# A change to a kernel

A Trainium2 kernel in Tile for eight cores. Each change is traced through the code before it is run; then its result is given, and at the end why.

## The inputs

From the reference program:

~~~python
kernel_name = 'mk_seq_preln_d1_jaxref_r8_90b794'
~~~

The reference program's inputs, by name, type and shape, before any split over the cores:

~~~text
L0_attn_x: bfloat16 [4, 1024, 128]
L0_attn_wq: bfloat16 [128, 128]
L0_attn_w_down: bfloat16 [128, 64]
L0_attn_wk_up: bfloat16 [64, 128]
L0_attn_wv_up: bfloat16 [64, 128]
L0_attn_wo: bfloat16 [128, 128]
L0_ffn_gate_w: bfloat16 [8, 128]
L0_ffn_gate_k: bfloat16 [8, 128, 512]
L0_ffn_up_k: bfloat16 [8, 128, 512]
L0_ffn_down_k: bfloat16 [8, 512, 128]
L0_ffn_sh_gate: bfloat16 [128, 256]
L0_ffn_sh_up: bfloat16 [128, 256]
L0_ffn_sh_down: bfloat16 [256, 128]
~~~

## The kernel

This version passes the check below. Parts that the changes do not touch are left out, as marked.

~~~python
import numpy as np
import ml_dtypes
from contextlib import ExitStack
from concourse import mybir, bass
BF = mybir.dt.bfloat16
F32 = mybir.dt.float32
I32 = mybir.dt.int32
ACT = mybir.ActivationFunctionType
ALU = mybir.AluOpType
AX = mybir.AxisListType
B, T, E, H, D = 4, 1024, 128, 16, 8
NE, F, FS = 8, 512, 256
EPS = 1e-5
SCALE = float(1.0 / np.sqrt(D))
SAFE = 70.0
def _guard_tabs():
    e = np.arange(128)
    hb = (e[:, None] // 8 == e[None, :] // 8).astype(np.float32)
    q, key = np.arange(128)[:, None], np.arange(256)[None, :]
    nm = np.where(key // 32 <= q // 16, 0.0, -1e30)
    return np.concatenate([hb, nm, np.ones((128, 1))], axis=1).astype(np.float32)
def input_shard_spec():
    return {"L0_attn_x": (("core_a", "core_b"), None, None)}
def _rope():
    inv = 1.0 / 10000.0 ** (np.arange(0, D, 2, dtype=np.float32) / D)
    ang = np.outer(np.arange(T, dtype=np.float32), inv)
    e = np.arange(E)
    cos = np.cos(ang)[:, (e % D) // 2].T
    sin = np.sin(ang)[:, (e % D) // 2].T * np.where(e % 2 == 0, -1.0, 1.0)[:, None]
    return np.stack([cos, sin], axis=1).astype(ml_dtypes.bfloat16)
def _consts():
    c = np.zeros((128, 320), np.float32)
    c[:, 0:128] = np.eye(128)
    key, q = np.arange(128)[:, None], np.arange(64)[None, :]
    c[:, 128:192] = (key // 32) <= (q // 16)
    c[:, 192:256] = c[:, 128:192]
    for h in range(16):
        c[8 * h:8 * h + 8, 256 + h] = 1.0
    return c.astype(ml_dtypes.bfloat16)
def kernel(tc, ins, outs):
    nc = tc.nc
    x, out = ins["L0_attn_x"], outs[0]
    wq, wd = ins["L0_attn_wq"], ins["L0_attn_w_down"]
    wk, wv, wo = ins["L0_attn_wk_up"], ins["L0_attn_wv_up"], ins["L0_attn_wo"]
    gw, gk, uk, dk = ins["L0_ffn_gate_w"], ins["L0_ffn_gate_k"], ins["L0_ffn_up_k"], ins["L0_ffn_down_k"]
    sg, su, sd = ins["L0_ffn_sh_gate"], ins["L0_ffn_sh_up"], ins["L0_ffn_sh_down"]
    ropek_d = nc.inline_tensor(_rope(), name="ropek_tab")
    cst_d = nc.inline_tensor(_consts(), name="cst_tab")
    gt_d = nc.inline_tensor(_guard_tabs(), name="guard_tab")
    id32_d = nc.inline_tensor(np.eye(128, dtype=np.float32), name="id32_tab")
    with tc.sbuf_pool(name="w", bufs=1) as W, tc.sbuf_pool(name="wk", bufs=2) as K, \
            tc.psum_pool(name="ps", bufs=1) as PS, ExitStack() as stack:
        PA = stack.enter_context(tc.psum_pool(name="pa", bufs=1))
        def ps2(name, dtype=F32, shape=None):
            return PA.tile(shape or [128, 1024], dtype, tag="s", bufs=2, name=name)
        def psp(name, dtype=F32, shape=None):
            return PA.tile(shape or [128, 512], dtype, tag="p", bufs=1, name=name)
        def pst(name, dtype=F32, shape=None):
            return PS.tile(shape or [128, 512], dtype, tag="t", bufs=1, name=name)
        epst = W.tile([128, 1], F32, name="epst")
        nc.vector.memset(epst[:], EPS)
        zt = W.tile([128, 512], BF, name="zt")
        nc.vector.memset(zt[:], 0.0)
        wsq = W.tile([128, 1], F32, name="wsq")
        s2_pe = nc.tensor.snap((nc.tensor.partition_id() & 1) * 2)
        s2_dv = nc.vector.snap((nc.vector.partition_id() & 1) * 2)
        xt = W.tile([128, 2, 4, E], BF, name="xt")
        xr = x[0].rearrange("(hh p i) e -> hh p (i e)", i=4, hh=2)
        nc.sync.dma_start(out=xt[:, 0].rearrange("p i e -> p (i e)"), in_=xr[0])
        cst = W.tile([128, 320], BF, name="cst")
        nc.scalar.dma_start(out=cst[:], in_=cst_d[:])
        wd_s = W.tile([E, 64], BF, name="wd_s")
        nc.scalar.dma_start(out=wd_s[:], in_=wd[:])
        nc.sync.dma_start(out=xt[:, 1].rearrange("p i e -> p (i e)"), in_=xr[1])
        wkv_s = W.tile([64, 2, E], BF, name="wkv_s")
        nc.sync.dma_start(out=wkv_s[:, 0], in_=wk[:])
        nc.sync.dma_start(out=wkv_s[:, 1], in_=wv[:])
        nc.scalar.activation(wsq[:], epst[:], ACT.Sqrt, bias=epst[:])
        wq2 = W.tile([E, 2, E], BF, name="wq2")
        nc.sync.dma_start(out=wq2[:, 0], in_=wq[:])
        ropek = W.tile([128, 2, T], BF, name="ropek")
        nc.sync.dma_start(out=ropek[:, :, 0:512], in_=ropek_d[:, :, 0:512])
        nc.sync.dma_start(out=ropek[:, :, 512:], in_=ropek_d[:, :, 512:])
        ropeq = ropek[:].rearrange("e a (r i) -> e a r i", i=4)
        wo_s = W.tile([E, E], BF, name="wo_s")
        nc.sync.dma_start(out=wo_s[:], in_=wo[:])
        id32 = W.tile([128, 128], F32, name="id32")
        nc.sync.dma_start(out=id32[:], in_=id32_d[:])
        gtab = W.tile([128, 385], F32, name="gtab")
        nc.sync.dma_start(out=gtab[:], in_=gt_d[:])
        gw_s = W.tile([NE, E], BF, name="gw_s")
        nc.sync.dma_start(out=gw_s[:], in_=gw[:])
        sgu_s = W.tile([E, 2, FS], BF, name="sgu_s")
        nc.sync.dma_start(out=sgu_s[:, 0], in_=sg[:])
        nc.sync.dma_start(out=sgu_s[:, 1], in_=su[:])
        sd_s = W.tile([128, 2, E], BF, name="sd_s")
        nc.sync.dma_start(out=sd_s[:], in_=sd[:].rearrange("(p c) d -> p c d", c=2))
        gk_s = W.tile([E, NE, F], BF, name="gk_s")
        uk_s = W.tile([E, NE, F], BF, name="uk_s")
        dk_s = W.tile([128, NE, 4, E], BF, name="dk_s")
        for e0 in range(0, NE, 4):
            nc.sync.dma_start(out=gk_s[:, e0:e0 + 4], in_=gk[e0:e0 + 4].rearrange("n d f -> d n f"))
            nc.sync.dma_start(out=uk_s[:, e0:e0 + 4], in_=uk[e0:e0 + 4].rearrange("n d f -> d n f"))
            nc.sync.dma_start(out=dk_s[:, e0:e0 + 4], in_=dk[e0:e0 + 4].rearrange("n (p c) d -> p n c d", c=4))
        ident = cst[:, 0:128]
        dmask = cst[:, 128:256]
        hm = W.tile([128, H], F32, name="hm")
        nc.gpsimd.tensor_copy(out=hm[:], in_=cst[:, 256:272])
        va = W.tile([128, 8, H, 9], BF, name="va")
        nc.gpsimd.memset(va[:, :, :, 8:9], 1.0)
        warm = ps2("warm")
        nc.tensor.matmul(warm[:, 0:256], lhsT=zt[:, 0:128], rhs=zt[:, bass.ds(s2_pe, 256)], start=True, stop=True)
        for m in range(2):
            nc.tensor.matmul(warm[:, 512 * m:512 * m + 512], lhsT=zt[:, 0:128], rhs=zt[:], start=True, stop=True)
        wdv = W.tile([128, 1], BF, name="wdv")
        nc.vector.tensor_copy(out=wdv[:], in_=zt[:, bass.ds(s2_dv, 1)])
        def swap_pairs(eng, dst, src):
            d3 = dst.rearrange("k (n two) -> k n two", two=2)
            s3 = src.rearrange("k (n two) -> k n two", two=2)
            for a in range(2):
                if eng is nc.scalar:
                    eng.copy(out=d3[:, :, a], in_=s3[:, :, 1 - a])
                else:
                    eng.tensor_copy(out=d3[:, :, a], in_=s3[:, :, 1 - a])
        swap_pairs(nc.gpsimd, wq2[:, 1], wq2[:, 0])
        mv = W.tile([128, 2, 4, 2], F32, name="mv")
        rs = W.tile([128, 2, 4], F32, name="rs")
        xn = W.tile([128, 2, 4, E], BF, name="xn")
        xnT = W.tile([E, 256, 4], BF, name="xnT")
        xnf = xnT[:].rearrange("e p i -> e (p i)")
        wex = W.tile([128, 1], F32, name="wex")
        st = W.tile([128, 2, 4, 6], F32, name="st")
        def bn_stats(hh, i):
            nc.vector.bn_stats(out=st[:, hh, i], in_=xt[:, hh, i])
        def bn_aggr(hh):
            for i in range(4):
                nc.vector.bn_aggr(out=mv[:, hh, i], in_=st[:, hh, i])
        nb1 = W.tile([128, 2], F32, name="nb1")
        def ln1_norm(hh, i, eng):
            rsc = rs[:, hh, i:i + 1]
            if eng is nc.scalar:
                eng.activation(xn[:, hh, i], xt[:, hh, i], ACT.Identity, scale=rsc, bias=nb1[:, i:i + 1])
            else:
                eng.tensor_scalar(out=xn[:, hh, i], in0=xt[:, hh, i], scalar1=mv[:, hh, i, 0:1], scalar2=rsc,
                                  op0=ALU.subtract, op1=ALU.mult)
        def ln1_transpose(hh, g, ps):
            pt = ps("pt", BF, [128, 1024])
            ptv = pt[:, 0:256].rearrange("e (i p) -> e i p", i=2)
            for i in range(2):
                nc.tensor.transpose(ptv[:, i], xn[:, hh, 2 * g + i], ident)
            return ptv
        def ln1_evac(hh, g, ptv, eng):
            xh = xnf[:, 512 * hh:512 * hh + 512].rearrange("e (p i) -> e p i", i=4)[:, :, 2 * g:2 * g + 2]
            if eng is nc.scalar:
                eng.copy(out=xh, in_=ptv.rearrange("e i p -> e p i"))
            else:
                eng.tensor_copy(out=xh, in_=ptv.rearrange("e i p -> e p i"))
        qm = W.tile([128, 2, H, 256], BF, name="qm")
        qT = W.tile([128, 512], BF, name="qT")
        kT = W.tile([128, T], BF, name="kT")
        def proj_q_mm(hf, ps):
            q_ps = ps("q_ps")
            for a in range(2):
                nc.tensor.matmul(q_ps[:, 256 * a:256 * a + 256], lhsT=wq2[:, a],
                                 rhs=xnT[:, 128 * hf:128 * hf + 128, bass.ds(s2_pe, 2)], start=True, stop=True)
            return q_ps
        def proj_q_mult(hf, q_ps):
            tmp = K.tile([128, 2, 256], BF, name="rtmp")
            nc.vector.tensor_tensor(out=tmp[:].rearrange("e a (r j) -> e a r j", j=2),
                                    in0=q_ps[:, 0:512].rearrange("e (a r j) -> e a r j", a=2, j=2),
                                    in1=ropeq[:, :, 128 * hf:128 * hf + 128, bass.ds(s2_dv, 2)], op=ALU.mult)
            return tmp
        def proj_q_add(hf, tmp):
            nc.vector.tensor_tensor(out=qT[:, 256 * hf:256 * hf + 256], in0=tmp[:, 0], in1=tmp[:, 1], op=ALU.add)
        def proj_q(hf, ps):
            proj_q_add(hf, proj_q_mult(hf, proj_q_mm(hf, ps)))
        def mask_q(hf, h, eng):
            dst, src, sc = qm[:, hf, h], qT[:, 256 * hf:256 * hf + 256], hm[:, h:h + 1]
            if eng is nc.scalar:
                nc.scalar.activation(dst, src, ACT.Copy, scale=sc)
            else:
                eng.tensor_scalar_mul(dst, src, sc)
        def proj_k_mm(lo, n, ps):
            k_ps = ps("k_ps")
            for a in range(2):
                nc.tensor.matmul(k_ps[:, n * a:n * a + n], lhsT=wk2[:, a], rhs=xnf[:, lo:lo + n], start=True, stop=True)
            return k_ps
        def proj_k_mult(lo, n, k_ps):
            tmp = K.tile([128, 2, n], BF, name=f"rtmp{n}")
            nc.vector.tensor_tensor(out=tmp[:], in0=k_ps[:, 0:2 * n].rearrange("e (a n) -> e a n", a=2),
                                    in1=ropek[:, :, lo:lo + n], op=ALU.mult)
            return tmp
        def proj_k_add(lo, n, tmp):
            nc.vector.tensor_tensor(out=kT[:, lo:lo + n], in0=tmp[:, 0], in1=tmp[:, 1], op=ALU.add)
        def proj_k(lo, n, ps):
            proj_k_add(lo, n, proj_k_mult(lo, n, proj_k_mm(lo, n, ps)))
        def proj_v(c, ps):
            v_ps = ps("v_ps")
            for t in (2 * c, 2 * c + 1):
                nc.tensor.matmul(v_ps[:, 128 * (t % 2):128 * (t % 2) + 128], lhsT=xnf[:, 128 * t:128 * t + 128], rhs=wvc[:],
                                 start=True, stop=True)
            nc.vector.tensor_copy(out=va[:, 2 * c:2 * c + 2, :, 0:8],
                                  in_=v_ps[:, 0:256].rearrange("k (t h d) -> k t h d", t=2, d=8))
        def emit_scores(hf, o_ps, pieces):
# ... lines 205 to 215 left out
            p_sb = K.tile([128, 2, 512], BF, name="p_sb", bufs=8)
            nc.scalar.activation(p_sb[:, :, 0:off], s_ps[:].rearrange("k (b n) -> k b n", b=2)[:, :, 0:off], ACT.Exp, scale=SCALE)
            def mask():
                dst = [(o, n) for (pair, t, o, q0, n) in locs if t >= 4 * hf]
                if dst:
# ... lines 221 to 223 left out
                    else:
                        step = dst[1][0] - dst[0][0]
                        assert all(o == step * k for k, (o, n) in enumerate(dst))
                        pd = p_sb[:].rearrange("k b (c n) -> k b c n", n=step)[:, :, 0:len(dst), 0:64]
                        md = dmask[:, 0:64]
                    sh = [128, 2, pd.shape[2], pd.shape[3]]
                    nc.vector.tensor_tensor(out=pd, in0=pd, in1=md.unsqueeze(1).unsqueeze(1).to_broadcast(sh), op=ALU.mult)
            def av():
                todo = []
                for (pair, t, o, q0, n) in locs:
                    for b in range(2):
                        for m in range(2):
                            c0 = 128 * m - q0
                            if c0 <= -128:
                                continue
                            lo = max(c0, 0)
                            todo.append((lo - c0, m, 2 * pair + b, b, o + lo, t))
                todo.sort(key=lambda z: -z[0])
                return [lambda a=a: one(*a) for a in todo]
            def one(p0, m, h, b, lo, t):
                nc.tensor.matmul(o_ps[p0:128, 144 * m + 9 * h:144 * m + 9 * h + 9], lhsT=p_sb[:, b, lo:lo + 128 - p0],
                                 rhs=va[:, t, h], start=False, stop=False, skip_group_check=True)
            return mask, av
        gT = W.tile([E, NE], F32, name="gT")
        x2bs, xcs = {}, {}
        top2 = W.tile([128, 2, 8], F32, name="top2")
        nc.gpsimd.memset(top2[:], 3e38)
        mhalf = W.tile([128, 2], F32, name="mhalf")
        nc.gpsimd.memset(mhalf[:], -0.5)
        memo = {}
        def wt(shape, dtype, name):
            if name not in memo:
                memo[name] = W.tile(shape, dtype, name=name)
            return memo[name]
        def transition(hf, o_ps, mk_y, redo=False):
            cpy = (lambda o, i: nc.scalar.copy(out=o, in_=i)) if hf else (lambda o, i: nc.vector.tensor_copy(out=o, in_=i))
            an = wt([128, 2, H, D], BF, name=f"an{hf}")
            if not redo:
                ov = o_ps[:, 0:288].rearrange("p (m h n) -> p m h n", m=2, n=9)
                rden = wt([128, 2, H], F32, name=f"rden{hf}")
                for m in range(2):
                    nc.vector.reciprocal(rden[:, m], ov[:, m, :, 8])
                for m in range(2):
                    nc.vector.tensor_tensor(out=an[:, m], in0=ov[:, m, :, 0:8], in1=rden[:, m].unsqueeze(2).to_broadcast([128, H, D]), op=ALU.mult)
            yield
            aT_ps = pst("aT_ps", BF, [128, 1024])
            for m in range(2):
# ... lines 271 to 306 left out
            for j in range(2):
                nc.tensor.transpose(x2_ps[:, 128 * j:128 * j + 128], xn2[:, j], id32[:])
            x2f = wt([E, 256], F32, name=f"x2f{hf}")
            x2b = wt([E, 256], BF, name=f"x2b{hf}")
            yield
            cpy(x2f[:], x2_ps[:, 0:256])
            cpy(x2b[:], x2_ps[:, 0:256])
            yield
            lg_ps = pst("lg_ps")
            for j in range(2):
                nc.tensor.matmul(lg_ps[:, NE * j:NE * j + NE], lhsT=x2f[:, 128 * j:128 * j + 128], rhs=gT[:], start=True, stop=True)
            lg = lg_ps[:, 0:16].rearrange("p (j n) -> p j n", j=2)
            yield
            top = wt([128, 2, 8], F32, name=f"top{hf}")
            for j in range(2):
                nc.vector.max(out=top[:, j], in_=lg[:, j])
            z = wt([128, 2, NE], F32, name=f"z{hf}")
            th = wt([128, 2, NE], F32, name=f"th{hf}")
            ex = wt([128, 2, NE], F32, name=f"ex{hf}")
            nc.vector.tensor_tensor(out=z[:], in0=top[:, :, 0:1].to_broadcast([128, 2, NE]), in1=lg, op=ALU.subtract)
            pick = wt([128, 2, NE], F32, name=f"pick{hf}")
            nc.vector.tensor_copy(out=top2[:, :, 0:2], in_=top[:, :, 0:2])
            for j in range(2):
                nc.vector.match_replace(out=pick[:, j], in_to_replace=top2[:, j], in_values=lg[:, j], imm_value=3e38)
            yield
            nc.scalar.activation(th[:], z[:], ACT.Tanh, scale=0.5)
            num = wt([128, 2, NE], F32, name=f"num{hf}")
            nc.gpsimd.tensor_scalar_add(z[:], th[:], 1.0)
            nc.gpsimd.tensor_scalar(out=num[:], in0=th[:], scalar1=-1.0, scalar2=1.0, op0=ALU.mult, op1=ALU.add)
            nc.gpsimd.tensor_scalar(out=pick[:], in0=pick[:], scalar1=1e38, scalar2=None, op0=ALU.is_ge)
            yield
            nc.vector.reciprocal(z[:], z[:])
            nc.gpsimd.tensor_tensor(out=ex[:], in0=num[:], in1=z[:], op=ALU.mult)
            nc.gpsimd.tensor_tensor(out=pick[:], in0=pick[:], in1=ex[:], op=ALU.mult)
            yield
            den = wt([128, 2], F32, name=f"den{hf}")
            nc.vector.reduce_sum(out=den[:], in_=ex[:], axis=AX.X)
            nc.vector.reciprocal(den[:], den[:])
            cw = wt([128, 2, NE], BF, name=f"cw{hf}")
            nc.gpsimd.tensor_tensor(out=cw[:], in0=pick[:], in1=den[:].unsqueeze(2).to_broadcast([128, 2, NE]), op=ALU.mult)
            xc = wt([E, NE, 256], BF, name=f"xc{hf}")
            xnb = wt([128, 2, E], BF, name=f"xnb{hf}")
            (nc.vector if redo else nc.gpsimd).tensor_copy(out=xnb[:], in_=xn2[:])
            dg = wt([128, 2, NE, 128], BF, name=f"dg{hf}")
            def diag(g, j, eng=nc.gpsimd):
                eng.tensor_tensor(out=dg[:, j, 4 * g:4 * g + 4], in0=ident.unsqueeze(1).to_broadcast([128, 4, 128]),
                                  in1=cw[:, j, 4 * g:4 * g + 4].unsqueeze(2).to_broadcast([128, 4, 128]), op=ALU.mult)
            x2bs[hf], xcs[hf] = x2b, xc
            for g in range(2):
                for j in range(1 if hf else 2):
                    diag(g, j)
            if hf:
                yield
                diag(0, 1, nc.vector)
                yield
                diag(1, 1, nc.vector)
            for n in range(0, NE, 2):
                yield
                xc_ps = pst("xc_ps")
                for n1 in range(2):
                    for j in range(2):
                        nc.tensor.matmul(xc_ps[:, 256 * n1 + 128 * j:256 * n1 + 128 * j + 128], lhsT=xnb[:, j], rhs=dg[:, j, n + n1],
                                         start=True, stop=True)
                yield
                cpy(xc[:, n:n + 2].rearrange("e n t -> e (n t)"), xc_ps[:])
        class Pair:
            def __init__(self, y_ps, ws, x2, ux, split):
                self.y, self.ws, self.x2, self.ux, self.split = y_ps, ws, x2, ux, split
                self.sl = K.tile([128, 512], BF, name="sl", bufs=3)
                self.a = K.tile([128, 512], BF, name="a", bufs=4)
            def tile(self, name):
                return PF.tile([128, 512], F32, tag="f", bufs=5, name=name)
            def mm(self, ps, k, w, rhs):
                nc.tensor.matmul(ps[:, 256 * k:256 * k + 256], lhsT=w, rhs=rhs, start=True, stop=True)
            def first(self):
                self.p0 = self.tile("f0")
                (g0, u0, _), (g1, u1, _) = self.ws
                self.mm(self.p0, 0, g0, self.x2)
                self.mm(self.p0, 1, *((u0, self.ux) if self.split else (g1, self.x2)))
            def second(self):
                self.p1 = self.tile("f1")
                (g0, u0, _), (g1, u1, _) = self.ws
                self.mm(self.p1, 0, *((g1, self.x2) if self.split else (u0, self.ux)))
                self.mm(self.p1, 1, u1, self.ux)
            def silu(self):
                if self.split:
                    for k, ps in enumerate((self.p0, self.p1)):
                        nc.scalar.activation(self.sl[:, 256 * k:256 * k + 256], ps[:, 0:256], ACT.Silu)
                else:
                    nc.scalar.activation(self.sl[:], self.p0[:], ACT.Silu)
            def mult(self):
                if self.split:
                    for k, ps in enumerate((self.p0, self.p1)):
                        c = slice(256 * k, 256 * k + 256)
                        nc.vector.tensor_tensor(out=self.a[:, c], in0=ps[:, 256:512], in1=self.sl[:, c], op=ALU.mult)
                else:
                    nc.vector.tensor_tensor(out=self.a[:], in0=self.p1[:], in1=self.sl[:], op=ALU.mult)
            def down(self, k):
                for j in range(2):
                    nc.tensor.matmul(self.y[:, 128 * j:128 * j + 128], lhsT=self.a[:, 256 * k + 128 * j:256 * k + 128 * j + 128],
                                     rhs=self.ws[k][2], start=False, stop=False, skip_group_check=True)
        sgv = sgu_s[:].rearrange("d g (p c) -> d g c p", c=2)
        gkv = gk_s[:].rearrange("d n (p c) -> d n c p", c=4)
        ukv = uk_s[:].rearrange("d n (p c) -> d n c p", c=4)
        NB = 2 + 4 * NE
        LAG = 6
        def pair(hf, p):
            x2b, xc = x2bs[hf], xcs[hf]
            if p == 0:
                return Pair(ys[hf], [(sgv[:, 0, c], sgv[:, 1, c], sd_s[:, c]) for c in range(2)], x2b[:], x2b[:], False)
            n, c0 = divmod(2 * p - 2, 4)
            ws = [(gkv[:, n, c], ukv[:, n, c], dk_s[:, n, c]) for c in (c0, c0 + 1)]
            return Pair(ys[hf], ws, x2b[:], xc[:, n], hf == 1 and 2 * p + 2 == NB)
        def ffn(hook):
            ps = []
            for i in range(2 * NB + LAG):
                p, k = divmod(i, 2)
                if p < NB:
                    if k == 0:
                        ps.append(pair(p // (NB // 2), p % (NB // 2)))
                        ps[p].first()
                    else:
                        ps[p].second()
                if k == 0 and 0 <= p - 1 < NB:
                    ps[p - 1].silu()
                if k == 1 and 0 <= p - 1 < NB:
                    ps[p - 1].mult()
                if i >= LAG:
                    ps[(i - LAG) // 2].down(k)
                if i in (NB + LAG + 2, 2 * NB + LAG - 1):
                    send(i // NB - 1, ys[i // NB - 1])
                hook(i)
        ovw = out[:].rearrange("b (hf p s j) e -> hf p b (s j e)", hf=2, p=128, s=2)
        def send(hf, y_ps):
            mine = W.tile([128, 256], BF, name=f"mine{hf}")
            every = W.tile([128, 8, 256], BF, name=f"every{hf}")
            nc.vector.tensor_copy(out=mine[:], in_=y_ps[:, 0:256])
            with tc.collective(replica_groups=[list(range(8))], shared_outs=[every[:]], sems=1) as cc:
                (recv,) = cc.sems
                cc.remote_dma_broadcast_einops(every[:], mine[:], remote_sem=recv, repeat="R p f -> S p R f")
                cc.wait_inc(recv, 16, acquire=[every[:]])
            ev = every[:].rearrange("p (b s) f -> p b (s f)", s=2)
            for b in range(2):
                eng = nc.scalar if (hf == 1 and b == 1) else nc.sync
                eng.dma_start(out=ovw[hf][:, 2 * b:2 * b + 2], in_=ev[:, 2 * b:2 * b + 2])
        def masks(hf, lo, hi, eng=nc.vector):
            if eng is nc.gpsimd:
                sh = [128, hi - lo, 256]
                eng.tensor_tensor(out=qm[:, hf, lo:hi], in0=qT[:, 256 * hf:256 * hf + 256].unsqueeze(1).to_broadcast(sh),
                                  in1=cst[:, 256 + lo:256 + hi].unsqueeze(2).to_broadcast(sh), op=ALU.mult)
                return
            for h in range(lo, hi):
                mask_q(hf, h, eng)
        MANUAL = {mybir.EngineType.PE, mybir.EngineType.DVE, mybir.EngineType.Activation}
        oB = PS.tile([128, 512], F32, tag="o", bufs=1, name="oB")
        oA = PS.tile([128, 512], F32, tag="y", bufs=1, name="oA")
        def keep_warm(n):
            for _ in range(n):
                nc.tensor.matmul(oA[:, 0:128], lhsT=zt[:, 0:128], rhs=zt[:, 0:128], start=True, stop=True, skip_group_check=True)
        with tc.manual_schedule(engines=MANUAL):
# ... lines 467 to 473 left out
            wdT = W.tile([64, E], BF, name="wdT")
            sd = W.tile([128, 2, 4], F32, name="sd")
# ... lines 476 to 481 left out
            wk2 = W.tile([E, 2, E], BF, name="wk2")
            wvc = W.tile([E, E], BF, name="wvc")
# ... lines 484 to 516 left out
        ys = {}
        def mk_y(hf, tag):
            def f():
                if hf not in ys:
                    ys[hf] = PS.tile([128, 512], F32, tag=tag, bufs=1, name=f"y{hf}")
                return ys[hf]
            return f
        mxq = W.tile([128, 1], F32, name="mxq")
        mxk = W.tile([128, 2], F32, name="mxk")
        gfl = W.tile([128, 2], F32, name="gfl")
        cnt = W.tile([1, 1], I32, name="cnt")
        def absmax(dst, src):
            nc.vector.tensor_reduce(out=dst, in_=src, axis=AX.X, op=ALU.max, apply_absolute_value=True)
        def guard_bound():
            absmax(mxk[:, 1:2], kT[:, 512:1024])
            nc.vector.tensor_tensor(out=mxk[:, 0:1], in0=mxk[:, 0:1], in1=mxk[:, 1:2], op=ALU.max)
            nc.vector.tensor_tensor(out=gfl[:, 0:1], in0=mxk[:, 0:1], in1=mxq[:], op=ALU.mult)
            yield
            b_ps = psp("b_ps")
            nc.tensor.matmul(b_ps[:, 0:1], lhsT=gtab[:, 0:128], rhs=gfl[:, 0:1], start=True, stop=True)
            nc.vector.tensor_scalar(out=gfl[:, 1:2], in0=b_ps[:, 0:1], scalar1=SCALE, scalar2=SAFE, op0=ALU.mult, op1=ALU.is_le)
            yield
            c_ps = psp("c_ps")
            nc.tensor.matmul(c_ps[0:1, 0:1], lhsT=gfl[:, 1:2], rhs=gtab[:, 384:385], start=True, stop=True)
            nc.vector.tensor_copy(out=cnt[:], in_=c_ps[0:1, 0:1])
        def safe_head(h):
            o_ps = psp("so_ps")
            sv = K.tile([128, 1024], F32, name="sv", bufs=1)
            sp = K.tile([128, 1024], BF, name="sp", bufs=1)
            pT = K.tile([128, 1024], BF, name="pT", bufs=1)
            mx = K.tile([128, 4], F32, name="smx", bufs=1)
            rd = K.tile([128, 4], F32, name="srd", bufs=1)
# ... lines 549 to 571 left out
            for u in range(2):
                nc.vector.tensor_scalar_mul(memo["an0"][:, u, bass.ds(h, 1)], ov[:, u:u + 1, 0:8], rd[:, u:u + 1])
            oav = oA[:, 0:288].rearrange("p (m h n) -> p m h n", m=2, n=9)
            for m in range(2):
                nc.vector.tensor_copy(out=oav[:, m, bass.ds(h, 1)], in_=ov[:, 2 + m:3 + m])
        engs = mybir.ALL_ENGINES
        trB = transition(0, oB, mk_y(0, "o"))
        gb = guard_bound()
        tiles = [(0, oB, [(2 * g, 0), (2 * g + 1, 0)]) for g in range(4)]
        tiles += [(0, oB, [(2 * g, 3), (2 * g, 1), (2 * g + 1, 3), (2 * g + 1, 1)]) for g in range(4)]
        tiles += [(0, oB, [(4 * g + k, 2) for k in range(4)]) for g in range(2)]
        NT0 = len(tiles)
        tiles += [(1, oA, [(p, 0), (p, 1)]) for p in range(8)] + [(1, oA, [(p, 2), (p, 3)]) for p in range(6)]
        tiles += [(1, oA, [(2 * g, 4), (2 * g + 1, 4)]) for g in range(2)]
        tiles += [(1, oA, [(2 * g, 6), (2 * g + 1, 6), (4 + g, 4)]) for g in range(4)]
        tiles += [(1, oA, [(2 * g, 7), (2 * g, 5), (2 * g + 1, 7), (2 * g + 1, 5)]) for g in range(4)]
        tiles += [(1, oA, [(p, 2), (p, 3)]) for p in range(6, 8)]
        NT = len(tiles)
        fin, avq = [], []
        stepsB = (2, 3, 3, 4, 5, 7, 9, 10, 11, 12, 13, 14, 15, 19, 20, 21, 22, 23, 24, 25, 26)
        def hook0(g):
            if g == 0:
                masks(0, 4, 8)
            if g == 1:
                masks(0, 8, 12)
                proj_k(128, 256, psp)
            if g == 2:
                proj_v(0, pst)
                proj_k(384, 128, psp)
            if g == 3:
                proj_v(1, pst)
            if g == 4:
                memo["pt0"] = ln1_transpose(1, 0, pst)
                ln1_evac(1, 0, memo["pt0"], nc.vector)
            if g == 5:
                memo["pt1"] = ln1_transpose(1, 1, psp)
                ln1_evac(1, 1, memo["pt1"], nc.vector)
            if g == 6:
                proj_q(1, psp)
                for p in (3, 5, 7):
                    masks(1, 2 * p, 2 * p + 2, nc.gpsimd)
            if g == 7:
                masks(1, 0, 2)
            if g == 8:
                masks(1, 2, 4)
            if g == 9:
                gT_ps = pst("gT_ps", BF, [128, 1024])
                nc.tensor.transpose(gT_ps[:, 0:NE], gw_s[:], ident[0:NE, 0:NE])
                nc.vector.tensor_copy(out=gT[:], in_=gT_ps[:, 0:NE])
                nc.tensor.matmul(oA[:, 0:288], lhsT=zt[:, 0:128], rhs=zt[:, 0:288], start=True, stop=False, skip_group_check=True)
# ... lines 622 to 636 left out
        with tc.manual_schedule(engines=MANUAL):
            for g in range(NT + 3):
# ... lines 639 to 644 left out
                if g >= NT:
                    nc.tensor.matmul(wps[:], lhsT=zt[:, 0:128], rhs=zt[:], start=True, stop=True)
                if 0 <= g - 3:
                    avq += fin[g - 3][1]()
                    n = len(avq) if g >= NT - 1 or g == NT0 + 2 else 10
                    for f in avq[:n]:
                        f()
                    avq = avq[n:]
                hook0(g) if g < NT0 else hook1(g - NT0)
            nok = nc.values_load(cnt[:], engines=engs, min_val=0, max_val=128)
        with tc.If(nok < 128, preferred_fallthrough_block=True):
            with tc.For_i(0, H, hint_engines=()) as h:
                safe_head(h)
            for _ in transition(0, None, mk_y(0, "o"), redo=True):
                pass
        stack.close()
        PF = stack.enter_context(tc.psum_pool(name="pf", bufs=1, reuse_waits="tile"))
        trA = transition(1, oA, mk_y(1, "y"))
        stepsA = (0, 2, 4, 6, 9, 15, 17, 18, 20, 23, 24, 26, 28, 30, 31, 32, 34, 38, 40, 46, 48, 54, 56)
        def hook(i):
            for _ in range(stepsA.count(i)):
                next(trA, None)
        with tc.manual_schedule(engines=MANUAL):
            ffn(hook)
~~~

## The check

Each version is built for the chip and then run in the instruction-level simulator with its race detector on. The run must end, and the outputs must be finite and agree with the reference within bounds. A version can fail by a data race, a semaphore race, a deadlock, NaN or inf, wrong values, a read of memory that it has not written, or a refusal by the build. The simulator fills memory that was never written with NaN and refuses most reads of bytes that still belong to an earlier tile. Tile gives a tile its slot at its first write; tiles of one tag take their slots in the order in which the code first writes them, while other ready work may be reordered; a deadlock over slots is found when the kernel is built.

## Change 1, to the kernel above

~~~diff
--- before.py
+++ after.py
@@ -13,12 +13,17 @@
 EPS = 1e-5
 SCALE = float(1.0 / np.sqrt(D))
 SAFE = 70.0
+CAP = 96
 def _guard_tabs():
     e = np.arange(128)
     hb = (e[:, None] // 8 == e[None, :] // 8).astype(np.float32)
     q, key = np.arange(128)[:, None], np.arange(256)[None, :]
     nm = np.where(key // 32 <= q // 16, 0.0, -1e30)
     return np.concatenate([hb, nm, np.ones((128, 1))], axis=1).astype(np.float32)
+def _route_tabs():
+    p, c = np.arange(128)[:, None], np.arange(128)[None, :]
+    t = np.concatenate([p <= c, np.ones((128, 128)), np.arange(1, CAP + 1)[None, :] + 0 * p], axis=1)
+    return t.astype(ml_dtypes.bfloat16)
 def input_shard_spec():
     return {"L0_attn_x": (("core_a", "core_b"), None, None)}
 def _rope():
@@ -47,6 +52,7 @@
     ropek_d = nc.inline_tensor(_rope(), name="ropek_tab")
     cst_d = nc.inline_tensor(_consts(), name="cst_tab")
     gt_d = nc.inline_tensor(_guard_tabs(), name="guard_tab")
+    rt_d = nc.inline_tensor(_route_tabs(), name="route_tab")
     id32_d = nc.inline_tensor(np.eye(128, dtype=np.float32), name="id32_tab")
     with tc.sbuf_pool(name="w", bufs=1) as W, tc.sbuf_pool(name="wk", bufs=2) as K, \
             tc.psum_pool(name="ps", bufs=1) as PS, ExitStack() as stack:
@@ -86,6 +92,9 @@
         nc.sync.dma_start(out=wo_s[:], in_=wo[:])
         id32 = W.tile([128, 128], F32, name="id32")
         nc.sync.dma_start(out=id32[:], in_=id32_d[:])
+        rtab = W.tile([128, 256 + CAP], BF, name="rtab")
+        nc.sync.dma_start(out=rtab[:], in_=rt_d[:])
+        iota = rtab[:, 256:256 + CAP]
         gtab = W.tile([128, 385], F32, name="gtab")
         nc.sync.dma_start(out=gtab[:], in_=gt_d[:])
         gw_s = W.tile([NE, E], BF, name="gw_s")
@@ -245,7 +254,11 @@
                                  rhs=va[:, t, h], start=False, stop=False, skip_group_check=True)
             return mask, av
         gT = W.tile([E, NE], F32, name="gT")
-        x2bs, xcs = {}, {}
+        x2bs = {}
+        cnt2 = W.tile([1, 2, NE], F32, name="cnt2")
+        xgs, pTs, wss, vals, xnbs, cws = {}, {}, {}, {}, {}, {}
+        cmf = W.tile([1, 1], F32, name="cmf")
+        cmax = W.tile([1, 1], I32, name="cmax")
         top2 = W.tile([128, 2, 8], F32, name="top2")
         nc.gpsimd.memset(top2[:], 3e38)
         mhalf = W.tile([128, 2], F32, name="mhalf")
@@ -325,117 +338,177 @@
             ex = wt([128, 2, NE], F32, name=f"ex{hf}")
             nc.vector.tensor_tensor(out=z[:], in0=top[:, :, 0:1].to_broadcast([128, 2, NE]), in1=lg, op=ALU.subtract)
             pick = wt([128, 2, NE], F32, name=f"pick{hf}")
+            sel = wt([128, 2, NE], BF, name=f"sel{hf}")
             nc.vector.tensor_copy(out=top2[:, :, 0:2], in_=top[:, :, 0:2])
             for j in range(2):
                 nc.vector.match_replace(out=pick[:, j], in_to_replace=top2[:, j], in_values=lg[:, j], imm_value=3e38)
-            yield
+            nc.vector.tensor_scalar(out=sel[:], in0=pick[:], scalar1=1e38, scalar2=None, op0=ALU.is_ge)
+            yield
+            pos_ps = pst("pos_ps")
+            nc.tensor.matmul(pos_ps[:, 0:NE], lhsT=rtab[:, 0:128], rhs=sel[:, 0], start=True, stop=True)
+            for j in range(2):
+                nc.tensor.matmul(pos_ps[:, NE:2 * NE], lhsT=rtab[:, 128 - 128 * j + 0:256 - 128 * j], rhs=sel[:, j],
+                                 start=(j == 0), stop=(j == 1))
+            for j in range(2):
+                nc.tensor.matmul(pos_ps[0:1, 16:16 + NE], lhsT=rtab[:, 128:129], rhs=sel[:, j], start=(j == 0), stop=(j == 1))
             nc.scalar.activation(th[:], z[:], ACT.Tanh, scale=0.5)
             num = wt([128, 2, NE], F32, name=f"num{hf}")
             nc.gpsimd.tensor_scalar_add(z[:], th[:], 1.0)
             nc.gpsimd.tensor_scalar(out=num[:], in0=th[:], scalar1=-1.0, scalar2=1.0, op0=ALU.mult, op1=ALU.add)
-            nc.gpsimd.tensor_scalar(out=pick[:], in0=pick[:], scalar1=1e38, scalar2=None, op0=ALU.is_ge)
+            val = wt([128, 2, NE], F32, name=f"val{hf}")
+            nc.vector.tensor_tensor(out=val[:], in0=pos_ps[:, 0:16].rearrange("p (j n) -> p j n", j=2), in1=sel[:], op=ALU.mult)
+            nc.vector.tensor_copy(out=cnt2[:, hf], in_=pos_ps[0:1, 16:16 + NE])
             yield
             nc.vector.reciprocal(z[:], z[:])
             nc.gpsimd.tensor_tensor(out=ex[:], in0=num[:], in1=z[:], op=ALU.mult)
-            nc.gpsimd.tensor_tensor(out=pick[:], in0=pick[:], in1=ex[:], op=ALU.mult)
+            nc.gpsimd.tensor_tensor(out=pick[:], in0=sel[:], in1=ex[:], op=ALU.mult)
             yield
             den = wt([128, 2], F32, name=f"den{hf}")
             nc.vector.reduce_sum(out=den[:], in_=ex[:], axis=AX.X)
             nc.vector.reciprocal(den[:], den[:])
             cw = wt([128, 2, NE], BF, name=f"cw{hf}")
             nc.gpsimd.tensor_tensor(out=cw[:], in0=pick[:], in1=den[:].unsqueeze(2).to_broadcast([128, 2, NE]), op=ALU.mult)
-            xc = wt([E, NE, 256], BF, name=f"xc{hf}")
             xnb = wt([128, 2, E], BF, name=f"xnb{hf}")
             (nc.vector if redo else nc.gpsimd).tensor_copy(out=xnb[:], in_=xn2[:])
-            dg = wt([128, 2, NE, 128], BF, name=f"dg{hf}")
-            def diag(g, j, eng=nc.gpsimd):
-                eng.tensor_tensor(out=dg[:, j, 4 * g:4 * g + 4], in0=ident.unsqueeze(1).to_broadcast([128, 4, 128]),
-                                  in1=cw[:, j, 4 * g:4 * g + 4].unsqueeze(2).to_broadcast([128, 4, 128]), op=ALU.mult)
-            x2bs[hf], xcs[hf] = x2b, xc
+            pm = wt([128, 2, NE, CAP], BF, name=f"pm{hf}")
+            xg = wt([E, NE, CAP], BF, name=f"xg{hf}")
+            pT = wt([CAP, NE, 256], BF, name=f"pT{hf}")
+            ws = wt([CAP, NE], F32, name=f"ws{hf}")
+            def onehot(j, lo, hi, eng):
+                for n in range(lo, hi):
+                    eng.tensor_scalar(out=pm[:, j, n], in0=iota, scalar1=val[:, j, n:n + 1], scalar2=None, op0=ALU.is_equal)
+            def gather(g):
+                xg_ps = pst("xg_ps")
+                for j in range(2):
+                    nc.tensor.matmul(xg_ps[:, 0:4 * CAP], lhsT=xnb[:, j], rhs=pm[:, j, 4 * g:4 * g + 4].rearrange("p n s -> p (n s)"),
+                                     start=(j == 0), stop=(j == 1))
+                return xg_ps
+            x2bs[hf], xgs[hf], pTs[hf], wss[hf], vals[hf], xnbs[hf], cws[hf] = x2b, xg, pT, ws, val, xnb, cw
+            if hf:
+                nc.vector.reduce_max(out=cmf[:], in_=cnt2[:].rearrange("o h n -> o (h n)"), axis=AX.X)
+                nc.vector.tensor_copy(out=cmax[:], in_=cmf[:])
             for g in range(2):
-                for j in range(1 if hf else 2):
-                    diag(g, j)
-            if hf:
+                for j in range(2):
+                    onehot(j, 4 * g, 4 * g + 2, nc.gpsimd)
+                    onehot(j, 4 * g + 2, 4 * g + 4, nc.vector)
                 yield
-                diag(0, 1, nc.vector)
+                xg_ps = gather(g)
                 yield
-                diag(1, 1, nc.vector)
-            for n in range(0, NE, 2):
+                cpy(xg[:, 4 * g:4 * g + 4].rearrange("e n s -> e (n s)"), xg_ps[:, 0:4 * CAP])
                 yield
-                xc_ps = pst("xc_ps")
-                for n1 in range(2):
+            for g in range(4):
+                pT_ps = pst("pT_ps", BF, [128, 1024])
+                for n in range(2):
                     for j in range(2):
-                        nc.tensor.matmul(xc_ps[:, 256 * n1 + 128 * j:256 * n1 + 128 * j + 128], lhsT=xnb[:, j], rhs=dg[:, j, n + n1],
-                                         start=True, stop=True)
+                        nc.tensor.transpose(pT_ps[0:CAP, 256 * n + 128 * j:256 * n + 128 * j + 128], pm[:, j, 2 * g + n], ident)
                 yield
-                cpy(xc[:, n:n + 2].rearrange("e n t -> e (n t)"), xc_ps[:])
-        class Pair:
-            def __init__(self, y_ps, ws, x2, ux, split):
-                self.y, self.ws, self.x2, self.ux, self.split = y_ps, ws, x2, ux, split
-                self.sl = K.tile([128, 512], BF, name="sl", bufs=3)
-                self.a = K.tile([128, 512], BF, name="a", bufs=4)
-            def tile(self, name):
-                return PF.tile([128, 512], F32, tag="f", bufs=5, name=name)
-            def mm(self, ps, k, w, rhs):
-                nc.tensor.matmul(ps[:, 256 * k:256 * k + 256], lhsT=w, rhs=rhs, start=True, stop=True)
-            def first(self):
-                self.p0 = self.tile("f0")
-                (g0, u0, _), (g1, u1, _) = self.ws
-                self.mm(self.p0, 0, g0, self.x2)
-                self.mm(self.p0, 1, *((u0, self.ux) if self.split else (g1, self.x2)))
-            def second(self):
-                self.p1 = self.tile("f1")
-                (g0, u0, _), (g1, u1, _) = self.ws
-                self.mm(self.p1, 0, *((g1, self.x2) if self.split else (u0, self.ux)))
-                self.mm(self.p1, 1, u1, self.ux)
-            def silu(self):
-                if self.split:
-                    for k, ps in enumerate((self.p0, self.p1)):
-                        nc.scalar.activation(self.sl[:, 256 * k:256 * k + 256], ps[:, 0:256], ACT.Silu)
-                else:
-                    nc.scalar.activation(self.sl[:], self.p0[:], ACT.Silu)
-            def mult(self):
-                if self.split:
-                    for k, ps in enumerate((self.p0, self.p1)):
-                        c = slice(256 * k, 256 * k + 256)
-                        nc.vector.tensor_tensor(out=self.a[:, c], in0=ps[:, 256:512], in1=self.sl[:, c], op=ALU.mult)
-                else:
-                    nc.vector.tensor_tensor(out=self.a[:], in0=self.p1[:], in1=self.sl[:], op=ALU.mult)
-            def down(self, k):
+                cpy(pT[:, 2 * g:2 * g + 2].rearrange("s n t -> s (n t)"), pT_ps[0:CAP, 0:512])
+                yield
+            ws_ps = pst("ws_ps")
+            for n in range(NE):
                 for j in range(2):
-                    nc.tensor.matmul(self.y[:, 128 * j:128 * j + 128], lhsT=self.a[:, 256 * k + 128 * j:256 * k + 128 * j + 128],
-                                     rhs=self.ws[k][2], start=False, stop=False, skip_group_check=True)
+                    nc.tensor.matmul(ws_ps[0:CAP, n:n + 1], lhsT=pm[:, j, n], rhs=cw[:, j, n:n + 1], start=(j == 0), stop=(j == 1))
+            yield
+            nc.vector.tensor_copy(out=ws[:], in_=ws_ps[0:CAP, 0:NE])
         sgv = sgu_s[:].rearrange("d g (p c) -> d g c p", c=2)
         gkv = gk_s[:].rearrange("d n (p c) -> d n c p", c=4)
         ukv = uk_s[:].rearrange("d n (p c) -> d n c p", c=4)
-        NB = 2 + 4 * NE
-        LAG = 6
-        def pair(hf, p):
-            x2b, xc = x2bs[hf], xcs[hf]
-            if p == 0:
-                return Pair(ys[hf], [(sgv[:, 0, c], sgv[:, 1, c], sd_s[:, c]) for c in range(2)], x2b[:], x2b[:], False)
-            n, c0 = divmod(2 * p - 2, 4)
-            ws = [(gkv[:, n, c], ukv[:, n, c], dk_s[:, n, c]) for c in (c0, c0 + 1)]
-            return Pair(ys[hf], ws, x2b[:], xc[:, n], hf == 1 and 2 * p + 2 == NB)
-        def ffn(hook):
-            ps = []
-            for i in range(2 * NB + LAG):
-                p, k = divmod(i, 2)
-                if p < NB:
-                    if k == 0:
-                        ps.append(pair(p // (NB // 2), p % (NB // 2)))
-                        ps[p].first()
+        class Unit:
+            def __init__(self, hf, n):
+                self.hf, self.n, self.y = hf, n, ys[hf]
+                self.w = 512 if n < 0 else 4 * CAP
+                self.sl = K.tile([128, 512], BF, name="sl", bufs=3)
+                self.a = K.tile([128, 512], BF, name="a", bufs=3)
+            def up(self, k):
+                ps = PF.tile([128, 512], F32, tag="f", bufs=4, name=f"f{k}")
+                if k == 0:
+                    self.p0 = ps
+                else:
+                    self.p1 = ps
+                for c in range(2 if self.n < 0 else 4):
+                    if self.n < 0:
+                        o, w, rhs = ps[:, 256 * c:256 * c + 256], sgv[:, k, c], x2bs[self.hf][:]
                     else:
-                        ps[p].second()
-                if k == 0 and 0 <= p - 1 < NB:
-                    ps[p - 1].silu()
-                if k == 1 and 0 <= p - 1 < NB:
-                    ps[p - 1].mult()
-                if i >= LAG:
-                    ps[(i - LAG) // 2].down(k)
-                if i in (NB + LAG + 2, 2 * NB + LAG - 1):
-                    send(i // NB - 1, ys[i // NB - 1])
-                hook(i)
+                        o, w, rhs = ps[:, CAP * c:CAP * c + CAP], (gkv, ukv)[k][:, self.n, c], xgs[self.hf][:, self.n]
+                    nc.tensor.matmul(o, lhsT=w, rhs=rhs, start=True, stop=True)
+            def silu(self):
+                nc.scalar.activation(self.sl[:, 0:self.w], self.p0[:, 0:self.w], ACT.Silu)
+            def mult(self):
+                nc.vector.tensor_tensor(out=self.a[:, 0:self.w], in0=self.p1[:, 0:self.w], in1=self.sl[:, 0:self.w], op=ALU.mult)
+            def down(self, k):
+                if self.n < 0:
+                    for j in range(2):
+                        nc.tensor.matmul(self.y[:, 128 * j:128 * j + 128], lhsT=self.a[:, 256 * k + 128 * j:256 * k + 128 * j + 128],
+                                         rhs=sd_s[:, k], start=False, stop=False, skip_group_check=True)
+                    return
+                self.yo = yo[0:CAP, 128 * (self.n % 4):128 * (self.n % 4) + 128]
+                for c in (2 * k, 2 * k + 1):
+                    nc.tensor.matmul(self.yo, lhsT=self.a[:, CAP * c:CAP * c + CAP], rhs=dk_s[:, self.n, c],
+                                     start=(c == 0), stop=(c == 3), skip_group_check=True)
+            def evac(self):
+                if self.n >= 0:
+                    self.yw = K.tile([CAP, 128], BF, name="yw", bufs=3)
+                    nc.scalar.activation(self.yw[:], self.yo, ACT.Copy, scale=wss[self.hf][:, self.n:self.n + 1])
+            def combine(self):
+                if self.n >= 0:
+                    for j in range(2):
+                        nc.tensor.matmul(self.y[:, 128 * j:128 * j + 128], lhsT=pTs[self.hf][:, self.n, 128 * j:128 * j + 128],
+                                         rhs=self.yw[:], start=False, stop=False, skip_group_check=True)
+        LAG = 4
+        units = []
+        NU = 9
+        def ffn_step(i):
+            p, k = divmod(i, 2)
+            def at(d):
+                q = (i - d) // 2
+                return units[q] if (i - d) % 2 == 0 and 0 <= q < len(units) else None
+            if p < 2 * NU:
+                if k == 0:
+                    units.append(Unit(p // NU, p % NU if p % NU < NE else -1))
+                units[p].up(k)
+            for d, f in ((1, "silu"), (2, "mult"), (LAG, 0), (LAG + 1, 1), (LAG + 1, "evac"), (LAG + 3, "combine")):
+                u = at(d)
+                if u is not None:
+                    u.down(f) if isinstance(f, int) else getattr(u, f)()
+        def overflow(hf, r, n):
+            vs = K.tile([128, 2, 1], F32, name="ovs", bufs=1)
+            p2 = K.tile([128, 2, CAP], BF, name="op2", bufs=1)
+            x2 = K.tile([E, CAP], BF, name="ox2", bufs=1)
+            sl = K.tile([128, 4, CAP], BF, name="osl", bufs=1)
+            a = K.tile([128, 4, CAP], BF, name="oa", bufs=1)
+            t2 = K.tile([CAP, 256], BF, name="ot2", bufs=1)
+            w2 = K.tile([CAP, 1], F32, name="ow2", bufs=1)
+            yw = K.tile([CAP, 128], BF, name="oyw", bufs=1)
+            nc.vector.tensor_scalar_add(vs[:], vals[hf][:, :, bass.ds(n, 1)], -float(CAP * r))
+            for j in range(2):
+                nc.vector.tensor_scalar(out=p2[:, j], in0=iota, scalar1=vs[:, j], scalar2=None, op0=ALU.is_equal)
+            ps = pst("ov_x")
+            for j in range(2):
+                nc.tensor.matmul(ps[:, 0:CAP], lhsT=xnbs[hf][:, j], rhs=p2[:, j], start=(j == 0), stop=(j == 1))
+            nc.vector.tensor_copy(out=x2[:], in_=ps[:, 0:CAP])
+            for k, wv in enumerate((gkv, ukv)):
+                ps = pst(f"ov_f{k}")
+                for c in range(4):
+                    nc.tensor.matmul(ps[:, CAP * c:CAP * c + CAP], lhsT=wv[:, bass.ds(n, 1), c], rhs=x2[:], start=True, stop=True)
+                pv = ps[:, 0:4 * CAP].rearrange("p (c s) -> p c s", c=4)
+                if k == 0:
+                    nc.scalar.activation(sl[:], pv, ACT.Silu)
+                else:
+                    nc.vector.tensor_tensor(out=a[:], in0=pv, in1=sl[:], op=ALU.mult)
+            ps = pst("ov_t")
+            for j in range(2):
+                nc.tensor.matmul(ps[0:CAP, 128 * j:128 * j + 128], lhsT=p2[:, j], rhs=ident, start=True, stop=True)
+            for j in range(2):
+                nc.tensor.matmul(ps[0:CAP, 256:257], lhsT=p2[:, j], rhs=cws[hf][:, j, bass.ds(n, 1)], start=(j == 0), stop=(j == 1))
+            nc.vector.tensor_copy(out=t2[:], in_=ps[0:CAP, 0:256])
+            nc.vector.tensor_copy(out=w2[:], in_=ps[0:CAP, 256:257])
+            ps = pst("ov_y")
+            for c in range(4):
+                nc.tensor.matmul(ps[0:CAP, 0:128], lhsT=a[:, c], rhs=dk_s[:, bass.ds(n, 1), c], start=(c == 0), stop=(c == 3))
+            nc.vector.tensor_scalar_mul(yw[:], ps[0:CAP, 0:128], w2[:])
+            for j in range(2):
+                nc.tensor.matmul(ys[hf][:, 128 * j:128 * j + 128], lhsT=t2[:, 128 * j:128 * j + 128], rhs=yw[:],
+                                 start=False, stop=False, skip_group_check=True)
         ovw = out[:].rearrange("b (hf p s j) e -> hf p b (s j e)", hf=2, p=128, s=2)
         def send(hf, y_ps):
             mine = W.tile([128, 256], BF, name=f"mine{hf}")
@@ -588,7 +661,7 @@
         tiles += [(1, oA, [(p, 2), (p, 3)]) for p in range(6, 8)]
         NT = len(tiles)
         fin, avq = [], []
-        stepsB = (2, 3, 3, 4, 5, 7, 9, 10, 11, 12, 13, 14, 15, 19, 20, 21, 22, 23, 24, 25, 26)
+        stepsB = (2, 3, 3, 4, 5, 7, 9, 10, 11, 12, 13, 14, 15, 15, 16, 17, 18, 18, 19, 20, 20, 21, 21, 22, 22, 23, 23, 24, 24, 25, 26)
         def hook0(g):
             if g == 0:
                 masks(0, 4, 8)
@@ -659,10 +732,28 @@
                 pass
         stack.close()
         PF = stack.enter_context(tc.psum_pool(name="pf", bufs=1, reuse_waits="tile"))
+        yo = PF.tile([128, 512], F32, tag="yo", bufs=1, name="yo")
         trA = transition(1, oA, mk_y(1, "y"))
-        stepsA = (0, 2, 4, 6, 9, 15, 17, 18, 20, 23, 24, 26, 28, 30, 31, 32, 34, 38, 40, 46, 48, 54, 56)
+        IF = 2 * NU
+        NI = 4 * NU + LAG + 4
+        stepsA = (0, 1, 2, 3, 4, 5, 6, 7, 8, 9, 10, 11, 12, 13, 14, 15, 16, 17, 18, 19, 20, 21, 22, 23, 24, 25, 26, 27, 28, 29, 30)
         def hook(i):
             for _ in range(stepsA.count(i)):
                 next(trA, None)
         with tc.manual_schedule(engines=MANUAL):
-            ffn(hook)
+            for i in range(IF):
+                hook(i)
+                ffn_step(i)
+            nov = nc.values_load(cmax[:], engines=engs, min_val=0, max_val=256)
+        with tc.If(nov > CAP, preferred_fallthrough_block=True):
+            with tc.For_i(0, NE, hint_engines=()) as n:
+                for hf in range(2):
+                    for r in range(1, -(-256 // CAP)):
+                        overflow(hf, r, n)
+        with tc.manual_schedule(engines=MANUAL):
+            for i in range(IF, NI):
+                hook(i)
+                ffn_step(i)
+                if i == IF + LAG + 4:
+                    send(0, ys[0])
+            send(1, ys[1])
~~~

### Trace

1. The diff, in order.
- `CAP = 96` and `_route_tabs` are added: a [128, 352] table of triangle, ones and 1..96.
- `rt_d`, `rtab` and `iota` add one SBUF tile and one sync DMA.
- `cnt2`, `cmf`, `cmax` and the dicts `xgs, pTs, wss, vals, xnbs, cws` replace `xcs`.
- `transition` gains `sel`, `pos_ps` (tag "t") and `val`. `dg` and `xc` become `pm`, `xg`, `pT` and `ws`. The yields change.
- `Pair`, `pair` and `ffn` become `Unit` and `ffn_step`. Tag "f" goes from 5 to 4 bufs, `a` from 4 to 3, and `yw` is new.
- `overflow` is new, on tag "t".
- `stepsB` has 31 entries. `yo` takes one bank of `PF`. `stepsA` is 0..30. The tail is two manual loops with an `If` between them.

2. PSUM banks. `PS` holds "t", "o" and "y", three banks. After `stack.close()`, `PF` holds "f" at 4 and "yo" at 1. That is 8, the bank count in the Trainium skill's PSUM page, so the space fits.

3. SBUF. Per half, `xc` (4096 bytes) and `dg` (4096) go; `pm` (3072), `xg` (1536), `pT` (4096) and a few small tiles come. With `rtab` (704), `yw` (3 × 256) and the overflow tiles, less one `a` buffer (1024), growth is a few KiB. The full total cannot be formed because lines are left out.

4. Routing. Do the positions come out right? `pos_ps[:, 0:NE]` takes `rtab[:, 0:128]` (p <= c), an inclusive prefix count over half j=0. For columns 8:16, j=0 uses `rtab[:, 128:256]` (all ones) and j=1 uses `rtab[:, 0:128]`. That is the whole first half plus the prefix of the second. Counts go to columns 16:24 on partition 0.
Each group finishes before the next `start=True`, so clearing the bank's bits loses no data. `val` multiplies by `sel`, leaving 0 for unselected tokens, and `iota` starts at 1. `val` has one PSUM operand. The values stay within 256, and `val` is F32. The routing is sound.

5. Gather and the new operands. The `xg_ps` groups are 384 columns of F32, inside one bank. `pT_ps[0:CAP]` receives the transpose of [128, 96] as [96, 128] in BF. GpSimd's `onehot` touches only SBUF. The operands are legal.

6. `yo` holds four 128-column regions in one bank. Could one unit's `start=(c == 0)` clear another's open group? Unit q runs `down(0)` at 2q+4 and `down(1)` at 2q+5, and unit q+1 starts at 2q+6. Groups never overlap, and data survives a bit clear. Tile orders the ACT `evac` against the next PE write to that bank.

7. Buffers of `Unit`. `sl` is written at 2q+1 and last read at 2q+2. `a` is written at 2q+2 and last read at 2q+5. At most two `a` tiles are live against 3 slots. "f" tiles are consumed within two steps. `yw` is written at 2q+5 and read at 2q+7, at most two live against 3. No slot cycle appears.

8. Counting the segments of `transition` is needed, since hooks now decide who writes first. Let h be the yields in the left-out middle. The old printed yields for hf=0 were 7 outside it (after `an`, before the x2 copy, after it, after `lg`, after `match_replace`, after `th`, after `ex`) plus 8 in the `xc` loop. That makes 15+h yields and 16+h calls; hf=1 has two more, 18+h.
Old `stepsB` has 21 entries and old `stepsA` has 23. Both match h = 5 exactly. Old `trA` is advanced only by `stepsA`, so h above 5 would have left the final `xc` copy unrun. The lower side rests on this exact double match, since the lines themselves are left out.

9. New segments, with h = 5. Twelve yields come first. Segment 13 then holds `den`, `cw`, `cmax` and `onehot` for g=0; 14 gathers; 15 copies; 16, 17 and 18 do g=1. Segments 19 to 26 are the four transpose and copy pairs of `pT`. Segment 27 issues the `ws_ps` matmuls, and segment 28 runs `nc.vector.tensor_copy(out=ws[:], in_=ws_ps[0:CAP, 0:NE])`. So 28 calls are needed and both lists have 31.

10. Half 0. `trB` makes its 28th call at `stepsB` entry 24, inside the first manual block, before any `Unit`. Every tile of half 0, `ws0` included, is written first.

11. Half 1 before the `If`. `stepsA` calls once per i, and `hook(i)` precedes `ffn_step(i)`, so hook(i) runs segment i+1. `cmax` is written at i=12, before `values_load` after i=17. `xg1` is complete at i=17 (segment 18). Unit 9, created at i=18 as `Unit(1, 0)`, reads it at i=18. This closes with no slack.

12. Half 1, `pT1`. `combine` has d = LAG+3 = 7, so unit 9 reads `pTs[1][:, 0]` at i=25. Group 0 is copied in segment 20, at i=19. For n=2, unit 11 combines at i=29 and its copy ran at i=21. For n=7, unit 16 combines at i=39 after a copy at i=25. All are written first.

13. Half 1, `ws1`. `evac` has d = LAG+1 = 5 and reads `scale=wss[self.hf][:, self.n:self.n + 1]`. For unit 9, (i-5)//2 = 9 gives i=23. `hook(23)` has run only segment 24, the copy of `pT` group 2. `ws1` is written in segment 28, at i=27.
Is there another writer of `ws1`? `wt` makes one tile per name. The redo path runs `transition(0, ...)` and writes only `ws0`. `overflow` writes `ow2`, not `ws1`. None exists.
Unit 9 at i=23 and unit 10 at i=25 therefore read `ws1` before any write in code order. Unit 11 at i=27 is the first to follow the copy. A dependency tracker has no earlier write for the read to wait on.

14. How far does that depend on h? A timely write needs segment 23+h at or before i=23, so h at most 1. The left-out middle spans 36 lines between `aT_ps` and the `x2_ps` transposes, and the tuned lists give 5. The fault is very likely.

15. The remaining places. `send(0)` falls at i=26; half 0's last `combine` is unit 7 at i=21 and the shared `down(1)` is at i=21. `send(1)` follows i=43: unit 17's `down(1)` is at i=39 and unit 16's `combine` at i=39. `overflow` rounds r=1, 2 cover up to 288 positions, and its tag "t" tiles are used one after another. Nothing worse appears there.

16. Forecast. The first fault met is the `evac` of units 9 and 10, scaling by `ws1` bytes that nothing has written. It is a read of unwritten memory. A refusal by the builder over the unplaced tile is a lesser possibility.

Verdict before the run: it reads memory that it has not written, or goes out of bounds (chance of passing: 9 in 100).

### Result

The version read memory that it had not written, or went out of bounds.

~~~text
concourse.bass_interp.WorkerFailure: Worker process crashed during simulation: 1 (exit code 1), 2 (exit code 1), 3 (exit code 1), 4 (exit code 1), 5 (exit code 1), 6 (exit code 1), 7 (exit code 1), 8 (exit code 1)
Worker 1 raised RuntimeError: Attempt to read data for sbuf tensor ws1_1587 (id: 166) accessed memory that's uninitialized
(The other workers' errors are in this exception's `raised`, and on stderr.)
~~~

## Trying a fix

Step 13 found this: the message's `ws1` is the tile that `evac` of unit 9 reads at i=23, four iterations before its copy at i=27. The numbers 1587 and 166 only identify that tile. `pm` and `cw` are ready earlier, so the `ws` block can precede the `pT` loop.

~~~diff
--- before.py
+++ after.py
@@ -397,4 +397,11 @@
                 cpy(xg[:, 4 * g:4 * g + 4].rearrange("e n s -> e (n s)"), xg_ps[:, 0:4 * CAP])
                 yield
+            ws_ps = pst("ws_ps")
+            for n in range(NE):
+                for j in range(2):
+                    nc.tensor.matmul(ws_ps[0:CAP, n:n + 1], lhsT=pm[:, j, n], rhs=cw[:, j, n:n + 1], start=(j == 0), stop=(j == 1))
+            yield
+            nc.vector.tensor_copy(out=ws[:], in_=ws_ps[0:CAP, 0:NE])
+            yield
             for g in range(4):
                 pT_ps = pst("pT_ps", BF, [128, 1024])
@@ -405,10 +412,4 @@
                 cpy(pT[:, 2 * g:2 * g + 2].rearrange("s n t -> s (n t)"), pT_ps[0:CAP, 0:512])
                 yield
-            ws_ps = pst("ws_ps")
-            for n in range(NE):
-                for j in range(2):
-                    nc.tensor.matmul(ws_ps[0:CAP, n:n + 1], lhsT=pm[:, j, n], rhs=cw[:, j, n:n + 1], start=(j == 0), stop=(j == 1))
-            yield
-            nc.vector.tensor_copy(out=ws[:], in_=ws_ps[0:CAP, 0:NE])
         sgv = sgu_s[:].rearrange("d g (p c) -> d g c p", c=2)
         gkv = gk_s[:].rearrange("d n (p c) -> d n c p", c=4)
~~~

With the likely h = 5, `ws1` is copied at i=19, before its first read at i=23. The `pT` copies move to i=21, 23, 25 and 27, still ahead of the combines of their groups at i=25, 29, 33 and 37. The working segments stay 28, and no tag "t" tile is open across the `If`. What remains is a hidden later fault, such as wrong values or a race around the second loop and `send`. Chance of passing: 85 in 100.

The patched version passed the check.

The patched version passes the simulator's check and cures the fault; it was not run on a chip. The two hunks were tested only together. The run does not prove h = 5, and the cause gives "its copy at i=27" without saying that this rests on left-out yields. The patch moves each `pT` copy two segments later and gives up no part of the change. The printed code shows no other place to mend.

## Why change 1 failed

The deciding rule is that the bytes of a per-partition scale must be written before an activation reads them, and it comes from the message. A read emitted before its write has no earlier write to wait for.

Before the change no side operand trailed: `dg` folded `cw` into `xc`. A chip would likely be harmed (not run): with h = 5, Activation would scale two experts' outputs by whatever SBUF held.

The trace in hindsight. The forecast was right. Step 13 decided it, and with h = 5 its numbers recount correctly.

Step 10 is false in "inside the first manual block": an earlier `tc.manual_schedule` block stands before `trB` is created, so it is the second. Its conclusion survives, but how `stepsB` advances `trB` is in lines that are left out.

Step 11 is false in "no slack": `hook(18)` runs before `ffn_step(18)`, so `xg1` could be completed one segment later than i=17 and still be written before unit 9 reads it.

Steps 8 to 14 rest on h = 5, inferred from list lengths. The message fits any h from 2 to 8, because the copy runs at i = 22 + h and `stepsA` ends at 30. The old 23-entry `stepsA` allows at most 5, since 18 + h calls were needed. The failing run therefore settles step 14's doubt without proving 5; the pass of the patched version does not prove 5 either. Step 16's lesser possibility, a build refusal, did not occur.

To carry over. When a generator's segments are interleaved by hand with their consumers under a manual schedule, compute for every tile the step that first writes it and the step that first reads it. Include small side operands such as a per-partition scale, and check each half separately.
